# A change to a kernel

A Trainium2 kernel in Tile for eight cores. Each change is traced through the code before it is run; then its result is given, and at the end why.

## The reference

~~~python
import numpy as np
import jax
import jax.numpy as jnp
def _softmax(x, axis=-1):
    return jax.nn.softmax(x, axis=axis)
def _gelu(x):
    return jax.nn.gelu(x, approximate=True)
def _silu(x):
    return jax.nn.silu(x)
def _sigmoid(x):
    return jax.nn.sigmoid(x)
def _layernorm(x, axis=-1, eps=1e-05):
    m = jnp.mean(x, axis=axis, keepdims=True)
    v = jnp.var(x, axis=axis, keepdims=True)
    return (x - m) / jnp.sqrt(v + eps)
def _scatter_add(tgt, idx, src, axis=0):
    return tgt.at[idx].add(src)
def _segment_sum(src, seg, n):
    return jax.ops.segment_sum(src, seg, n)
kernel_name = 'mk_xattn_ffn_d1_seqx_r8_828e6c'
def setup_float32(seed: int=0):
    np.random.seed(seed)
    _w = jnp.asarray
    def _rec_inputs():
        import jax
        import jax.numpy as jnp
        _rk = jax.random.key(0)
        x = 7.22e-05 + 1 * jax.random.normal(jax.random.fold_in(_rk, 1), (64, 128, 128), jnp.float32)
        _lenS = 128 - jax.random.randint(jax.random.fold_in(_rk, 7), (64,), 0, max(1, 128 // 4) + 1, jnp.int32)
        _lenS2 = 77 - jax.random.randint(jax.random.fold_in(_rk, 8), (64,), 0, max(1, 77 // 4) + 1, jnp.int32)
        _ctx_768P = jax.random.normal(jax.random.fold_in(_rk, 11), (64, 16, 96), jnp.float32)
        _ctx_768c = jax.random.dirichlet(jax.random.fold_in(_rk, 511), 0.3 * jnp.ones((16,), jnp.float32), (64, 77))
        _ctx_768t = jnp.einsum('bsk,bkd->bsd', _ctx_768c, _ctx_768P)
        _ctx_768t = _ctx_768t * jax.lax.rsqrt(jnp.mean(jnp.square(_ctx_768t)) + 1e-12) * 0.953939
        ctx_768 = 2.09791e-05 + 1.00001 * (_ctx_768t + 0.3 * jax.random.normal(jax.random.fold_in(_rk, 611), (64, 77, 96), jnp.float32))
        return (x, ctx_768)
    x, ctx_768 = _rec_inputs()
    def _L0_xattn_setup():
        import jax, jax.numpy as jnp
        import numpy as np
        NUM_HEADS = 16
        key = jax.random.key(0)
        ks = jax.random.split(key, 8)
        dim, cond_dim = (128, 96)
        B, N, condN = (4, 256, 128)
        s = lambda k, shp, fan: jax.random.normal(k, shp, dtype=jnp.float32) * fan ** (-0.5)
        return {'x': jax.random.normal(ks[0], (B, N, dim), dtype=jnp.float32), 'cond': jax.random.normal(ks[1], (B, condN, cond_dim), dtype=jnp.float32), 'q_w': s(ks[2], (dim, dim), dim), 'q_b': jnp.zeros((dim,), jnp.float32), 'kv_w': s(ks[3], (cond_dim, 2 * dim), cond_dim), 'kv_b': jnp.zeros((2 * dim,), jnp.float32), 'proj_w': s(ks[4], (dim, dim), dim), 'proj_b': jnp.zeros((dim,), jnp.float32)}
    _L0_xattn_all = _L0_xattn_setup()
    _L0_xattn_in = {k: v for k, v in _L0_xattn_all.items() if k in ('q_w', 'q_b', 'kv_w', 'kv_b', 'proj_w', 'proj_b')}
    del _L0_xattn_all
    def _L0_ffn_setup():
        import jax, jax.numpy as jnp
        import numpy as np
        E = 8
        K = 2
        D = 128
        H = 4 * D
        EPS = 1e-05
        TEMP = 1.5
        key = jax.random.key(0)
        ks = jax.random.split(key, 6)
        B, T = (2, 256)
        x = jax.random.normal(ks[0], (B, T, D), dtype=jnp.float32)
        gamma = jnp.ones((D,), dtype=jnp.float32)
        beta = jnp.zeros((D,), dtype=jnp.float32)
        router_w = jax.random.normal(ks[1], (E, D), dtype=jnp.float32) * 0.02
        W1 = jax.random.normal(ks[2], (E, D, H), dtype=jnp.float32) * 0.02
        W2 = jax.random.normal(ks[3], (E, H, D), dtype=jnp.float32) * 0.02
        return {'x': x, 'gamma': gamma, 'beta': beta, 'router_w': router_w, 'W1': W1, 'W2': W2}
    _L0_ffn_all = _L0_ffn_setup()
    _L0_ffn_in = {k: v for k, v in _L0_ffn_all.items() if k in ('gamma', 'beta', 'router_w', 'W1', 'W2')}
    del _L0_ffn_all
    return {'x': x, 'ctx_768': ctx_768, 'L0_xattn_q_w': _L0_xattn_in['q_w'], 'L0_xattn_q_b': _L0_xattn_in['q_b'], 'L0_xattn_kv_w': _L0_xattn_in['kv_w'], 'L0_xattn_kv_b': _L0_xattn_in['kv_b'], 'L0_xattn_proj_w': _L0_xattn_in['proj_w'], 'L0_xattn_proj_b': _L0_xattn_in['proj_b'], 'L0_ffn_gamma': _L0_ffn_in['gamma'], 'L0_ffn_beta': _L0_ffn_in['beta'], 'L0_ffn_router_w': _L0_ffn_in['router_w'], 'L0_ffn_W1': _L0_ffn_in['W1'], 'L0_ffn_W2': _L0_ffn_in['W2']}
def reference_float32(x, ctx_768, L0_xattn_q_w, L0_xattn_q_b, L0_xattn_kv_w, L0_xattn_kv_b, L0_xattn_proj_w, L0_xattn_proj_b, L0_ffn_gamma, L0_ffn_beta, L0_ffn_router_w, L0_ffn_W1, L0_ffn_W2):
    import jax
    import jax.numpy as jnp
    def _L0_xattn_ref(x, cond, q_w, q_b, kv_w, kv_b, proj_w, proj_b):
        import jax, jax.numpy as jnp
        import numpy as np
        NUM_HEADS = 16
        B, N, C = x.shape
        condN = cond.shape[1]
        H = NUM_HEADS
        hd = C // H
        scale = hd ** (-0.5)
        q = (x @ q_w + q_b).reshape(B, N, H, hd).transpose(0, 2, 1, 3)
        kv = (cond @ kv_w + kv_b).reshape(B, condN, 2, H, hd)
        k = kv[:, :, 0].transpose(0, 2, 1, 3)
        v = kv[:, :, 1].transpose(0, 2, 1, 3)
        attn = jnp.einsum('bhnd,bhmd->bhnm', q * scale, k)
        attn = jax.nn.softmax(attn, axis=-1)
        out = jnp.einsum('bhnm,bhmd->bhnd', attn, v)
        out = out.transpose(0, 2, 1, 3).reshape(B, N, C)
        return out @ proj_w + proj_b
    def _L0_ffn_ref(x, gamma, beta, router_w, W1, W2):
        import jax, jax.numpy as jnp
        import numpy as np
        E = 8
        K = 2
        D = 128
        H = 4 * D
        EPS = 1e-05
        TEMP = 1.5
        res = x
        mu = jnp.mean(x, axis=-1, keepdims=True)
        var = jnp.mean(jnp.square(x - mu), axis=-1, keepdims=True)
        xn = (x - mu) * jax.lax.rsqrt(var + EPS) * gamma + beta
        logits = jnp.einsum('btd,ed->bte', xn, router_w)
        probs = jax.nn.softmax(logits / TEMP, axis=-1)
        w, idx = jax.lax.top_k(probs, K)
        wdense = jnp.sum(jax.nn.one_hot(idx, E, dtype=w.dtype) * w[..., None], axis=-2)
        h = jax.nn.silu(jnp.einsum('btd,edf->betf', xn, W1))
        y = jnp.einsum('betf,efd->betd', h, W2)
        out = jnp.einsum('bte,betd->btd', wdense, y)
        return out + res
    x = x + _L0_xattn_ref(_layernorm(x, axis=-1), ctx_768, L0_xattn_q_w, L0_xattn_q_b, L0_xattn_kv_w, L0_xattn_kv_b, L0_xattn_proj_w, L0_xattn_proj_b)
    x = x + _L0_ffn_ref(_layernorm(x, axis=-1), L0_ffn_gamma, L0_ffn_beta, L0_ffn_router_w, L0_ffn_W1, L0_ffn_W2)
    return x
_drawn_inputs = setup_float32
def setup_float32(seed=0):
    import zlib
    import numpy as np
    out = dict(_drawn_inputs(seed))
    spreads = {'L0_xattn_q_b': (0.0, 0.347),
     'L0_xattn_kv_b': (0.0, 0.1),
     'L0_xattn_proj_b': (0.0, 0.1),
     'L0_ffn_gamma': (1.0, 0.6),
     'L0_ffn_beta': (0.0, 0.8)}
    factors = {'L0_ffn_router_w': 8.0, 'L0_ffn_W1': 8.0, 'L0_ffn_W2': 8.0}
    for name, (base, spread) in spreads.items():
        noise = np.random.default_rng([zlib.crc32(name.encode()), seed]).standard_normal(out[name].shape)
        drawn = base * np.exp(spread * noise) if base else spread * noise
        out[name] = jnp.asarray(drawn.astype(out[name].dtype))
    for name, factor in factors.items():
        out[name] = (out[name] * factor).astype(out[name].dtype)
    return out
def setup_inputs():
    return {k: jnp.asarray(v).astype(jnp.bfloat16) for k, v in setup_float32(0).items()}
def reference(**inputs):
    out = reference_float32(**{k: v.astype(jnp.float32) for k, v in inputs.items()})
    return jax.tree.map(lambda v: v.astype(jnp.bfloat16), out)
~~~

## The kernel

This version passes the check below.

~~~python
import numpy as np
import ml_dtypes
from concourse import mybir, bass
from concourse.libnrt import PhysicalAddress, logical_to_physical_core_id
from concourse.kernels.custom_comms.operand import get_peer_info
SH = ("core_a", "core_b", "hbm")
def input_shard_spec():
    return {"x": (SH, None, None), "ctx_768": (SH, None, None)}
def route_to_rank0(arm, rank):
    base = arm.logical - arm.logical % 8
    src, dst = (PhysicalAddress.from_phys(logical_to_physical_core_id(base + r, arm.node_id_4, trn_type="TRN2"),
                                          node_id=arm.node_id_4) for r in (rank, 0))
    return get_peer_info(src, dst)
def kernel(tc, ins, outs):
    nc = tc.nc
    bf = mybir.dt.bfloat16
    f32 = mybir.dt.float32
    AF = mybir.ActivationFunctionType
    OP = mybir.AluOpType
    AX = mybir.AxisListType
    x, ctx = ins["x"], ins["ctx_768"]
    out = outs[0]
    B, N, D, M, C, H, E, F = 8, 128, 128, 77, 96, 16, 8, 512
    scale = 8.0 ** -0.5
    mk_d = nc.inline_tensor(np.eye(128).astype(ml_dtypes.bfloat16))
    mf_d = nc.inline_tensor(np.eye(128, dtype=np.float32))
    from contextlib import ExitStack
    with ExitStack() as st:
        cp = st.enter_context(tc.sbuf_pool(name="cp", bufs=1))
        wk = st.enter_context(tc.sbuf_pool(name="wk", bufs=2))
        ps = st.enter_context(tc.psum_pool(name="ps", bufs=1))
        ET = mybir.EngineType
        st.enter_context(tc.manual_schedule(engines={ET.PE, ET.Activation, ET.DVE, ET.Pool, ET.SP}))
        def pA(name):
            return ps.tile([128, 2, 512], f32, name=name, tag="A", bufs=3)
        def pS(name, tag, dt=f32):
            return ps.tile([128, 512 if dt == f32 else 1024], dt, name=name, tag=tag, bufs=1)
        xs = cp.tile([128, B, D], bf, name="xs")
        cs = cp.tile([M, B, C], bf, name="cs")
        qw = cp.tile([D, D], bf, name="qw")
        kvw = cp.tile([C + 1, 2 * D], bf, name="kvw")
        cols = cp.tile([128, 3], bf, name="cols")
        idb = cp.tile([128, 128], bf, name="idb")[:]
        idf = cp.tile([128, 128], f32, name="idf")[:]
        qbr = cp.tile([1, D], bf, name="qbr")
        pb = cp.tile([128, D], bf, name="pb")
        pw = cp.tile([D, D], bf, name="pw")
        rw = cp.tile([E, D], bf, name="rw")
        w1 = cp.tile([D, E, F], bf, name="w1")
        w2 = cp.tile([128, E, 4, D], bf, name="w2")
        xr = x[:, :, :].rearrange("b n d -> n b d")
        cr = ctx[:, :, :].rearrange("b m c -> m b c")
        w1r = ins["L0_ffn_W1"][:, :, :].rearrange("e d f -> d e f")
        w2r = ins["L0_ffn_W2"][:, :, :].rearrange("e (c f) d -> f e c d", f=128)
        nc.sync.dma_start(out=xs[:, 0:2], in_=xr[:, 0:2])
        nc.scalar.dma_start(out=cs[:, 0:2], in_=cr[:, 0:2])
        nc.sync.dma_start(out=idb, in_=mk_d[:, :])
        nc.scalar.dma_start(out=kvw[0:C], in_=ins["L0_xattn_kv_w"][:, :])
        nc.sync.dma_start(out=qw[:], in_=ins["L0_xattn_q_w"][:, :])
        nc.gpsimd.dma_start(out=kvw[C:C + 1], in_=ins["L0_xattn_kv_b"][:].unsqueeze(0))
        nc.sync.dma_start(out=xs[:, 2:4], in_=xr[:, 2:4])
        nc.gpsimd.dma_start(out=qbr[:], in_=ins["L0_xattn_q_b"][:].unsqueeze(0))
        nc.sync.dma_start(out=cs[:, 2:8], in_=cr[:, 2:8])
        nc.sync.dma_start(out=xs[:, 4:8], in_=xr[:, 4:8])
        nc.sync.dma_start(out=idf, in_=mf_d[:, :])
        nc.sync.dma_start(out=pw[:], in_=ins["L0_xattn_proj_w"][:, :])
        nc.sync.dma_start(out=pb[:], in_=ins["L0_xattn_proj_b"][:].unsqueeze(0).to_broadcast([128, D]))
        nc.sync.dma_start(out=cols[:, 1:2], in_=ins["L0_ffn_gamma"][:].unsqueeze(1))
        nc.sync.dma_start(out=cols[:, 2:3], in_=ins["L0_ffn_beta"][:].unsqueeze(1))
        nc.sync.dma_start(out=rw[:], in_=ins["L0_ffn_router_w"][:, :])
        for e0 in range(0, E, 4):
            nc.sync.dma_start(out=w1[:, e0:e0 + 4], in_=w1r[:, e0:e0 + 4])
            for e in range(e0, e0 + 4):
                nc.sync.dma_start(out=w2[:, e], in_=w2r[:, e])
        nh = cp.tile([128, 8], f32, name="nh")
        nc.gpsimd.memset(nh[:], -0.5)
        dummy = cp.tile([128, 1], f32, name="dummy")
        nc.scalar.activation(dummy[:], nh[:, 0:1], AF.Exp)
        mx = cp.tile([128, 3, 2, 4, 2, 16], bf, name="mx")
        qwp = cp.tile([D, 2, 4, 2, 16], bf, name="qwp")
        qbp = cp.tile([1, 2, 4, 2, 16], bf, name="qbp")
        one = cp.tile([1, 1], bf, name="one")
        ctxT = cp.tile([C + 1, B * M], bf, name="ctxT")
        v9 = cp.tile([M, B, H, 9], bf, name="v9")
        qbs = cp.tile([128, 2], f32, name="qbs")
        colf = cp.tile([128, 2], f32, name="colf")
        gam, bet = colf[:, 0:1], colf[:, 1:2]
        rwT = cp.tile([D, E], bf, name="rwT")
        xb = cp.tile([128, B, D], f32, name="xb")
        st1 = cp.tile([128, B, 6], f32, name="st1")
        mv1 = cp.tile([128, B, 2], f32, name="mv1")
        r1 = cp.tile([128, B], f32, name="r1")
        xn = cp.tile([128, B, D], bf, name="xn")
        xnT = cp.tile([D, B * N], bf, name="xnT")
        qT = cp.tile([128, 2, B * N], bf, name="qT")
        kb = cp.tile([128, B, 4, M], bf, name="kb")
        kwm = cp.tile([C + 1, 4, D], bf, name="kwm")
        nc.vector.memset(kwm[:], 0.0)
        for j in range(2):
            nc.vector.memset(kwm[C:C + 1].rearrange("c (s j) (g k) -> c s j g k", j=2, k=32)[:, :, j, :, 16 * j + 8], 1.0)
        nc.vector.memset(ctxT[C:C + 1, :], 1.0)
        nc.vector.memset(qwp[:], 0.0)
        nc.vector.memset(qbp[:], 0.0)
        nc.vector.memset(one[:], 1.0)
        nc.vector.memset(v9[:, :, :, 8:9], 1.0)
        nc.vector.memset(mx[:], 0.0)
        def q_pad(dst, src, eng):
            for k in range(2):
                eng.tensor_copy(dst[:, k, :, :, 0:8], src[:].rearrange("d (g s j k) -> d s g j k", g=4, s=2, j=2)[:, k])
        def kwm_build():
            for j in range(4):
                src = kvw[:, 0:D].rearrange("c (g k) -> c g k", g=4)[:, :, 8 * j:8 * j + 8]
                dst = kwm[:, j].rearrange("c (g k) -> c g k", g=4)[:, :, 16 * (j % 2):16 * (j % 2) + 8]
                nc.scalar.copy(dst, src)
        def ln_stats(b0, b1):
            for b in range(b0, b1):
                nc.vector.bn_stats(st1[:, b], xs[:, b])
            for b in range(b0, b1):
                nc.vector.bn_aggr(mv1[:, b], st1[:, b])
            nc.vector.tensor_scalar(r1[:, b0:b1], mv1[:, b0:b1, 1], 1e-5, None, op0=OP.add)
            nc.gpsimd.tensor_tensor(r1[:, b0:b1], r1[:, b0:b1], nh[:, 0:b1 - b0], op=OP.pow)
        def ln_apply(b0, b1, eng):
            for b in range(b0, b1):
                eng.tensor_scalar(xn[:, b], xs[:, b], mv1[:, b, 0:1], r1[:, b:b + 1], op0=OP.subtract, op1=OP.mult)
        def q_t(b0, b1, tag):
            tp = pS("tp", tag, bf)
            for b in range(b0, b1):
                nc.tensor.transpose(tp[:, (b - b0) * 128:(b - b0 + 1) * 128], xn[:, b], idb)
            nc.scalar.copy(xnT[:, b0 * 128:b1 * 128], tp[:, 0:(b1 - b0) * 128])
        def q_bias(tag):
            qbt = pS("qbt", tag)
            for k in range(2):
                nc.tensor.matmul(qbt[:, k:k + 1], lhsT=qbp[:, k].rearrange("o g j k -> o (g j k)"), rhs=one[:], start=True, stop=True)
            nc.vector.tensor_scalar(qbs[:], qbt[:, 0:2], scale, None, op0=OP.mult)
        def q_mm(b0, b1, tag):
            w = (b1 - b0) * 128
            if tag == "A":
                o = [pA("qp")[:, 0, 0:w], pS("qp", "M")[:, 0:w]]
            else:
                t = pS("qp", tag)
                o = [t[:, k * w:(k + 1) * w] for k in range(2)]
            for k in range(2):
                nc.tensor.matmul(o[k], lhsT=qwp[:, k].rearrange("d g j k -> d (g j k)"), rhs=xnT[:, b0 * 128:b1 * 128], start=True, stop=True)
            for k in range(2):
                dst = qT[:, k, b0 * 128:b1 * 128]
                if tag == "A" and k == 1:
                    nc.vector.tensor_scalar(dst, o[k], scale, qbs[:, k:k + 1], op0=OP.mult, op1=OP.add)
                else:
                    nc.scalar.activation(dst, o[k], AF.Identity, bias=qbs[:, k:k + 1], scale=scale)
        def c_t(b0, b1, tag, copy):
            ctp = pS("ctp", tag, bf)
            for b in range(b0, b1):
                nc.tensor.transpose(ctp[0:C, (b - b0) * 78:(b - b0) * 78 + M], cs[:, b], idb[0:M, 0:M])
            copy(ctxT[0:C, b0 * M:b1 * M].rearrange("c (b m) -> c b m", m=M),
                 ctp[0:C, 0:78 * (b1 - b0)].rearrange("c (b m) -> c b m", m=78)[:, :, 0:M])
        def k_mm(b0, b1, copy, js=(0, 2)):
            w = (b1 - b0) * M
            for j0 in js:
                kp = pA("kp")
                for j in range(2):
                    nc.tensor.matmul(kp[:, j, 0:w], lhsT=kwm[:, j0 + j], rhs=ctxT[:, b0 * M:b1 * M], start=True, stop=True)
                copy(kb[:, b0:b1, j0:j0 + 2].rearrange("p b j m -> p j b m"), kp[:, :, 0:w].rearrange("p j (b m) -> p j b m", m=M))
        def k_mm1(b0, b1, j, tag):
            w = (b1 - b0) * M
            kp = pS("kp1", tag)
            nc.tensor.matmul(kp[:, 0:w], lhsT=kwm[:, j], rhs=ctxT[:, b0 * M:b1 * M], start=True, stop=True)
            nc.scalar.copy(kb[:, b0:b1, j], kp[:, 0:w].rearrange("p (b m) -> p b m", m=M))
        def v_mm(b0, b1, tag):
            vp = pS("vp", tag)
            for b in range(b0, b1):
                nc.tensor.matmul(vp[0:M, (b - b0) * 128:(b - b0 + 1) * 128], lhsT=ctxT[:, b * M:(b + 1) * M],
                                 rhs=kvw[:, D:2 * D], start=True, stop=True)
            nc.scalar.copy(v9[:, b0:b1, :, 0:8], vp[0:M, 0:(b1 - b0) * 128].rearrange("m (b h d) -> m b h d", h=H, d=8))
        x1 = cp.tile([128, B, D], f32, name="x1")
        st2 = cp.tile([128, B, 6], f32, name="st2")
        mv2 = cp.tile([128, B, 2], f32, name="mv2")
        va = cp.tile([128, 4, 2, 2], f32, name="va")
        ra = cp.tile([128, 4, 2, 2], f32, name="ra")
        zs = cp.tile([128, B, D], f32, name="zs")
        nm2 = cp.tile([128, 4, 2], f32, name="nm2")
        mr = cp.tile([128, 4, 2], f32, name="mr")
        res = cp.tile([128, B, D], f32, name="res")
        nbf = cp.tile([D, B * N], bf, name="nbf")
        lg = cp.tile([128, B, E], f32, name="lg")
        S_of, nm_of, P_of, O_of, on_of, ot_of, nf_of = {}, {}, {}, {}, {}, {}, {}
        def s_mm(b, u):
            S = pA("S")
            S_of[b, u] = S
            for k in range(2):
                for gg in range(2):
                    g = 2 * u + gg
                    nc.tensor.matmul(S[:, gg, k * 2 * M:(k + 1) * 2 * M], lhsT=qT[32 * g:32 * g + 32, k, b * 128:(b + 1) * 128],
                                     rhs=kb[32 * g:32 * g + 32, b, 2 * k:2 * k + 2].rearrange("p j m -> p (j m)"), start=True, stop=True)
        def s_max(b, u):
            S = S_of[b, u]
            nc.vector.tensor_reduce(mx[:, b % 3, :, 2 * u:2 * u + 2, :, 8].rearrange("p s g j -> p g s j"), S[:, :, 0:4 * M].rearrange("p g (s j m) -> p g s j m", s=2, m=M),
                                    op=OP.max, axis=AX.X, negate=True)
        def nm_t(b):
            S = S_of[b, 1]
            for k in range(2):
                nc.tensor.matmul(S[:, k, 320:448], lhsT=mx[:, b % 3, k].rearrange("p g j k -> p (g j k)"), rhs=idb,
                                 start=True, stop=True)
        def nm_add(b):
            qa = wk.tile([128, 2, 128], bf, name="qa")
            nc.vector.tensor_tensor(qa[:], S_of[b, 1][:, :, 320:448], qT[:, :, b * 128:(b + 1) * 128], op=OP.add)
            nm_of[b] = qa
        def t_mm(b, u):
            T = pA("T")
            qa = nm_of[b]
            for j in range(4):
                for gg in range(2):
                    g = 2 * u + gg
                    nc.tensor.matmul(T[0:M, gg, j * 128:(j + 1) * 128], lhsT=kb[32 * g:32 * g + 32, b, j],
                                     rhs=qa[32 * g:32 * g + 32, j // 2], start=True, stop=True)
            P = wk.tile([M, 2, 512], bf, name="P", bufs=3)
            nc.scalar.activation(P[:], T[0:M], AF.Exp)
            P_of[b, u] = P
        def pv(b, u):
            if b % 2 == 0 and u == 0:
                O_of[b // 2] = pS("O", "O")
            O, P = O_of[b // 2], P_of[b, u]
            for gg in range(2):
                for j in range(4):
                    h = (2 * u + gg) * 4 + j
                    c0 = (b % 2) * 144 + h * 9
                    nc.tensor.matmul(O[:, c0:c0 + 9], lhsT=P[:, gg, j * 128:(j + 1) * 128], rhs=v9[:, b, h],
                                     start=True, stop=True)
        def norm(p):
            Ov = O_of[p][:, 0:288].rearrange("p (h d) -> p h d", d=9)
            rec = wk.tile([128, 2 * H, 1], f32, name="rec")
            nc.vector.reciprocal(rec[:], Ov[:, :, 8:9])
            on = wk.tile([128, 2 * H, 8], bf, name="on")
            nc.vector.tensor_tensor(on[:], Ov[:, :, 0:8], rec[:].to_broadcast([128, 2 * H, 8]), op=OP.mult)
            on_of[p] = on
        def o_t(p, z_of=None):
            tl = pS("otp", "M")
            if z_of is not None:
                z_mm(z_of, tl, 256)
            on = on_of[p][:].rearrange("p h d -> p (h d)")
            for i in range(2):
                nc.tensor.matmul(tl[:, i * 128:(i + 1) * 128], lhsT=on[:, i * 128:(i + 1) * 128], rhs=idb, start=True, stop=True)
            ot = wk.tile([128, 256], bf, name="ot")
            (nc.scalar.copy if p < 3 else nc.vector.tensor_copy)(ot[:], tl[:, 0:256])
            ot_of[p] = ot
            if z_of is not None:
                z_out(z_of, tl, 256)
        def proj(p, z_of=None):
            pr = slice(2 * p, 2 * p + 2)
            pp = pS("pp", "M")
            if z_of is not None:
                z_mm(z_of, pp, 256)
            for i in range(2):
                nc.tensor.matmul(pp[:, i * 128:(i + 1) * 128], lhsT=ot_of[p][:, i * 128:(i + 1) * 128], rhs=pw[:], start=True, stop=True)
            nc.vector.tensor_tensor(x1[:, pr], pp[:, 0:256].rearrange("p (b d) -> p b d", d=D), xb[:, pr], op=OP.add)
            return pp
        def stat2(p):
            for b in (2 * p, 2 * p + 1):
                nc.vector.bn_stats(st2[:, b], x1[:, b])
            for b in (2 * p, 2 * p + 1):
                nc.vector.bn_aggr(mv2[:, b], st2[:, b])
        def rstd2(p):
            pr = slice(2 * p, 2 * p + 2)
            nc.vector.tensor_scalar(va[:, p, :, 0], mv2[:, pr, 1], 1e-5, None, op0=OP.add)
            nc.vector.tensor_scalar(va[:, p, :, 1], mv2[:, pr, 1], 1.0 + 1e-5, 1e-10, op0=OP.mult, op1=OP.add)
            nc.gpsimd.tensor_tensor(ra[:, p].rearrange("p b k -> p (b k)"), va[:, p].rearrange("p b k -> p (b k)"), nh[:, 0:4], op=OP.pow)
            if p < 1:
                nc.gpsimd.tensor_tensor(nm2[:, p], mv2[:, pr, 0], ra[:, p, :, 1], op=OP.mult)
                nc.gpsimd.tensor_scalar(nm2[:, p], nm2[:, p], -1.0, None, op0=OP.mult)
            nc.gpsimd.tensor_tensor(mr[:, p], mv2[:, pr, 0], ra[:, p, :, 0], op=OP.mult)
            nc.gpsimd.tensor_scalar(ra[:, p, :, 0], ra[:, p, :, 0], 1.0, None, op0=OP.add)
            for i in range(2):
                b = 2 * p + i
                nc.gpsimd.tensor_scalar(res[:, b], x1[:, b], ra[:, p, i, 0:1], mr[:, p, i:i + 1], op0=OP.mult, op1=OP.subtract)
        def zscale(p):
            for i in range(2):
                b = 2 * p + i
                if p < 1:
                    nc.scalar.activation(zs[:, b], x1[:, b], AF.Identity, bias=nm2[:, p, i:i + 1], scale=ra[:, p, i, 1:2])
                else:
                    nc.vector.tensor_scalar(zs[:, b], x1[:, b], mv2[:, b, 0:1], ra[:, p, i, 1:2], op0=OP.subtract, op1=OP.mult)
        def z_mm(p, tl, c0):
            for i in range(2):
                nc.tensor.transpose(tl[:, c0 + i * 128:c0 + (i + 1) * 128], zs[:, 2 * p + i], idf)
        def z_out(p, tl, c0):
            nf = wk.tile([128, 256], f32, name="nf")
            nc.vector.tensor_scalar(nf[:], tl[:, c0:c0 + 256], gam, bet, op0=OP.mult, op1=OP.add)
            hi = nbf[:, p * 256:(p + 1) * 256]
            nc.vector.tensor_copy(hi, nf[:])
            lo = wk.tile([128, 256], bf, name="lo")
            nc.gpsimd.tensor_tensor(lo[:], nf[:], hi, op=OP.subtract)
            lo_of[p] = lo
        lo_of = {}
        m8 = cp.tile([128, B, 8], f32, name="m8")
        def logit(p, c0=0, z_of=None):
            tl = pS("lp", "M")
            if z_of is not None:
                z_mm(z_of, tl, 256)
            for i in range(2):
                o = tl[:, c0 + i * E:c0 + (i + 1) * E]
                b = 2 * p + i
                nc.tensor.matmul(o, lhsT=nbf[:, b * 128:(b + 1) * 128], rhs=rwT[:], start=True, stop=False)
                nc.tensor.matmul(o, lhsT=lo_of[p][:, i * 128:(i + 1) * 128], rhs=rwT[:], start=False, stop=True)
            nc.vector.tensor_copy(lg[:, 2 * p:2 * p + 2], tl[:, c0:c0 + 2 * E].rearrange("p (b e) -> p b e", e=E))
            for b in (2 * p, 2 * p + 1):
                nc.vector.max(m8[:, b], lg[:, b])
            if z_of is not None:
                z_out(z_of, tl, 256)
        le = cp.tile([128, B, E], f32, name="le")
        lt = cp.tile([128, 4, E], f32, name="lt")
        sm = cp.tile([128, B, 1], f32, name="sm")
        sel = cp.tile([128, B, E], f32, name="sel")
        wd = cp.tile([128, B, E], f32, name="wd")
        def router_e(g):
            q = slice(4 * g, 4 * g + 4)
            nc.vector.tensor_tensor(le[:, q], lg[:, q], m8[:, q, 0:1].to_broadcast([128, 4, E]), op=OP.subtract)
            nc.scalar.activation(le[:, q], le[:, q], AF.Tanh, scale=0.5 / 1.5)
        def router_w(g):
            q = slice(4 * g, 4 * g + 4)
            nc.vector.tensor_scalar(lt[:], le[:, q], -1.0, 1.0, op0=OP.mult, op1=OP.add)
            nc.vector.reciprocal(lt[:], lt[:])
            nc.vector.scalar_tensor_tensor(le[:, q], le[:, q], 1.0, lt[:], op0=OP.add, op1=OP.mult)
            nc.vector.tensor_tensor(sel[:, q], lg[:, q], m8[:, q, 1:2].to_broadcast([128, 4, E]), op=OP.is_ge)
            nc.vector.tensor_reduce(sm[:, q], le[:, q], op=OP.add, axis=AX.X)
            nc.vector.reciprocal(sm[:, q], sm[:, q])
            nc.vector.tensor_tensor(sel[:, q], sel[:, q], sm[:, q].to_broadcast([128, 4, E]), op=OP.mult)
            nc.vector.tensor_tensor(wd[:, q], le[:, q], sel[:, q], op=OP.mult)
        every = cp.tile([128, B, 8, D], bf, name="every")
        yb = cp.tile([128, B, D], bf, name="yb")
        hs_of = {}
        groups = [(0, 4), (4, 7), (7, 8)]
        def mm1(g, e, c2s=(0, 1)):
            b0, b1 = groups[g]
            w = (b1 - b0) * 128
            if 0 in c2s:
                hs_of[g, e] = wk.tile([128, 4, 512], bf, name="hs", bufs=3)
            hs = hs_of[g, e]
            rhs = nbf[:, b0 * 128:b1 * 128]
            if w == 128:
                hp = pA("hp")
                for c in range(4):
                    nc.tensor.matmul(hp[:, 0, c * 128:(c + 1) * 128], lhsT=w1[:, e, c * 128:(c + 1) * 128], rhs=rhs, start=True, stop=True)
                nc.scalar.activation(hs[:, :, 0:128], hp[:, 0].rearrange("p (c n) -> p c n", c=4), AF.Silu)
                return
            for c2 in c2s:
                hp = pA("hp")
                for c in range(2):
                    nc.tensor.matmul(hp[:, c, 0:w], lhsT=w1[:, e, (2 * c2 + c) * 128:(2 * c2 + c + 1) * 128], rhs=rhs, start=True, stop=True)
                nc.scalar.activation(hs[:, 2 * c2:2 * c2 + 2, 0:w], hp[:, :, 0:w], AF.Silu)
        def mm2(g, e, tag=None):
            b0, b1 = groups[g]
            hs = hs_of[g, e]
            yp = pS("yp", tag or "OM"[e % 2])
            for t in range(b1 - b0):
                for c in range(4):
                    nc.tensor.matmul(yp[:, t * 128:(t + 1) * 128], lhsT=hs[:, c, t * 128:(t + 1) * 128], rhs=w2[:, e, c],
                                     start=(c == 0), stop=(c == 3))
            for t in range(b1 - b0):
                b = b0 + t
                o = res[:, b] if e < E - 1 else yb[:, b]
                nc.vector.scalar_tensor_tensor(o, yp[:, t * 128:(t + 1) * 128], wd[:, b, e:e + 1], res[:, b], op0=OP.mult, op1=OP.add)
        ov = out[:, :, :].rearrange("(r b) n d -> b n r d", r=8)
        def finish(k, b0, b1):
            dst = every[:, b0:b1]
            for arm in tc.SwitchCoreId([ET.Pool], n=256):
                rank = arm.logical % 8
                peer = route_to_rank0(arm, rank)
                for b in range(b0, b1):
                    cc.remote_dma(every[:, b, rank], yb[:, b], remote_sem=cc.sems[k], pid=peer.peer_pid,
                                  routing_id=peer.peer_routing_id, dma_engine_mask=peer.peer_dma_mask)
                if rank == 0:
                    inc = sum(route_to_rank0(arm, r).peer_dma_mask.bit_count() for r in range(8)) * (b1 - b0)
                    cc.wait_inc(cc.sems[k], inc, acquire=[dst])
            for b in range(b0, b1):
                nc.sync.dma_start(out=ov[b], in_=every[:, b])
        V, S, G = nc.vector.tensor_copy, nc.scalar.copy, nc.gpsimd
        G.memset(every[:, 0:2], 0.0)
        ln_stats(0, 2)
        kwm_build()
        c_t(0, 2, "O", V)
        q_pad(qwp, qw, nc.vector)
        q_pad(qbp, qbr, G)
        ln_apply(0, 2, nc.vector)
        q_bias("O")
        k_mm(0, 2, V)
        q_t(0, 2, "M")
        c_t(2, 8, "O", S)
        ln_stats(2, 4)
        q_mm(0, 2, "A")
        G.memset(every[:, 2:4], 0.0)
        s_mm(0, 0)
        s_mm(0, 1)
        ln_apply(2, 4, G)
        s_max(0, 0)
        s_max(0, 1)
        v_mm(0, 2, "M")
        k_mm(2, 8, S, (0,))
        k_mm1(2, 8, 2, "O")
        k_mm1(2, 8, 3, "M")
        nm_t(0)
        nm_add(0)
        s_mm(1, 0)
        s_max(1, 0)
        G.tensor_copy(colf[:], cols[:, 1:3])
        G.memset(every[:, 4:6], 0.0)
        for b in range(B + 1):
            odd = b % 2 == 1
            if b < B:
                t_mm(b, 0)
            if b + 1 < B:
                s_mm(b + 1, 1)
            if b == 0:
                q_t(2, 4, "M")
            if b > 0:
                pv(b - 1, 1)
            if b + 1 < B:
                s_max(b + 1, 1)
            if b == 0:
                q_mm(2, 4, "M")
                ln_stats(4, 6)
                ln_apply(4, 6, G)
            if b == 1:
                q_t(4, 6, "M")
                G.tensor_tensor(xb[:], xs[:], pb[:].unsqueeze(1).to_broadcast([128, B, D]), op=OP.add)
            if b == 2:
                v_mm(5, 8, "M")
            if b == 4:
                q_mm(6, 8, "M")
            if not odd and b >= 2:
                norm(b // 2 - 1)
            if odd and b >= 3:
                pp = proj((b - 3) // 2, 1 if b == 7 else None)
            if b == 5:
                zscale(0)
            if b == 7:
                z_out(1, pp, 256)
            if b < B:
                t_mm(b, 1)
            if b + 1 < B:
                nm_t(b + 1)
                nm_add(b + 1)
            if b + 2 < B:
                s_mm(b + 2, 0)
            if b < B:
                pv(b, 0)
            if b + 2 < B:
                s_max(b + 2, 0)
            if b == 0:
                v_mm(2, 5, "M")
            if b == 1:
                q_mm(4, 6, "M")
                ln_stats(6, 8)
                ln_apply(6, 8, G)
                G.memset(every[:, 6:8], 0.0)
            if 2 <= b < 8 and not odd:
                o_t(b // 2 - 1)
            if b == 3:
                q_t(6, 8, "M")
            if b == 5:
                tl = pS("ztp", "M")
                z_mm(0, tl, 0)
                nc.tensor.matmul(tl[:, 256:256 + E], lhsT=rw[:], rhs=idb[0:E, 0:E], start=True, stop=True)
                nc.vector.tensor_copy(rwT[:], tl[:, 256:256 + E])
                z_out(0, tl, 0)
            if odd and b >= 3:
                stat2((b - 3) // 2)
                rstd2((b - 3) // 2)
            if b == 6:
                zscale(1)
            if b == 7:
                logit(0)
                mm1(0, 0, (0,))
                logit(1)
                mm1(0, 0, (1,))
                router_e(0)
        cc = st.enter_context(tc.collective(replica_groups=[list(range(8))], shared_outs=[every[:]], sems=3))
        mm1(0, 1, (0,))
        zscale(2)
        router_w(0)
        o_t(3)
        mm1(0, 1, (1,))
        mm2(0, 0, "O")
        mm1(0, 2)
        mm2(0, 1, "M")
        mm1(0, 3)
        mm2(0, 2, "O")
        mm1(0, 4)
        pp = proj(3, 2)
        mm2(0, 3, "O")
        z_out(2, pp, 256)
        stat2(3)
        rstd2(3)
        mm1(0, 5)
        mm2(0, 4, "O")
        zscale(3)
        mm1(0, 6)
        mm2(0, 5, "M")
        mm1(0, 7)
        logit(2, 0, z_of=3)
        mm2(0, 6, "O")
        mm1(1, 0)
        logit(3)
        router_e(1)
        router_w(1)
        mm2(0, 7, "O")
        finish(0, 0, 4)
        for e in range(1, E):
            mm1(1, e)
            mm2(1, e - 1)
        mm1(2, 0)
        mm2(1, 7)
        finish(1, 4, 7)
        for e in range(1, E):
            mm1(2, e)
            mm2(2, e - 1)
        mm2(2, 7)
        finish(2, 7, 8)
~~~

## The check

Each version is built for the chip and then run in the instruction-level simulator with its race detector on. The run must end, and the outputs must be finite and agree with the reference within bounds. A version can fail by a data race, a semaphore race, a deadlock, NaN or inf, wrong values, a read of memory that it has not written, or a refusal by the build. The simulator fills memory that was never written with NaN and refuses most reads of bytes that still belong to an earlier tile. Tile gives a tile its slot at its first write; tiles of one tag take their slots in the order in which the code first writes them, while other ready work may be reordered; a deadlock over slots is found when the kernel is built.

## Change 1, to the kernel above

~~~diff
--- before.py
+++ after.py
@@ -72,6 +72,11 @@
             nc.sync.dma_start(out=w1[:, e0:e0 + 4], in_=w1r[:, e0:e0 + 4])
             for e in range(e0, e0 + 4):
                 nc.sync.dma_start(out=w2[:, e], in_=w2r[:, e])
+        every = nc.dram_tensor("every", [8, B, N, D], bf)
+        zt = cp.tile([128, 1, 1024], bf, name="zt")
+        nc.gpsimd.memset(zt[:], 0.0)
+        nc.sync.dma_start(out=every[:, :, :, :].flatten().rearrange("(p c f) -> p c f", p=128, f=1024),
+                          in_=zt[:].to_broadcast([128, 8, 1024]))
         nh = cp.tile([128, 8], f32, name="nh")
         nc.gpsimd.memset(nh[:], -0.5)
         dummy = cp.tile([128, 1], f32, name="dummy")
@@ -256,10 +261,10 @@
         def stat2(p):
             for b in (2 * p, 2 * p + 1):
                 nc.vector.bn_stats(st2[:, b], x1[:, b])
+        def rstd2(p):
+            pr = slice(2 * p, 2 * p + 2)
             for b in (2 * p, 2 * p + 1):
                 nc.vector.bn_aggr(mv2[:, b], st2[:, b])
-        def rstd2(p):
-            pr = slice(2 * p, 2 * p + 2)
             nc.vector.tensor_scalar(va[:, p, :, 0], mv2[:, pr, 1], 1e-5, None, op0=OP.add)
             nc.vector.tensor_scalar(va[:, p, :, 1], mv2[:, pr, 1], 1.0 + 1e-5, 1e-10, op0=OP.mult, op1=OP.add)
             nc.gpsimd.tensor_tensor(ra[:, p].rearrange("p b k -> p (b k)"), va[:, p].rearrange("p b k -> p (b k)"), nh[:, 0:4], op=OP.pow)
@@ -283,9 +288,12 @@
                 nc.tensor.transpose(tl[:, c0 + i * 128:c0 + (i + 1) * 128], zs[:, 2 * p + i], idf)
         def z_out(p, tl, c0):
             nf = wk.tile([128, 256], f32, name="nf")
-            nc.vector.tensor_scalar(nf[:], tl[:, c0:c0 + 256], gam, bet, op0=OP.mult, op1=OP.add)
+            if p < 1:
+                nc.scalar.activation(nf[:], tl[:, c0:c0 + 256], AF.Identity, bias=bet, scale=gam)
+            else:
+                nc.vector.tensor_scalar(nf[:], tl[:, c0:c0 + 256], gam, bet, op0=OP.mult, op1=OP.add)
             hi = nbf[:, p * 256:(p + 1) * 256]
-            nc.vector.tensor_copy(hi, nf[:])
+            (nc.gpsimd if p < 1 else nc.vector).tensor_copy(hi, nf[:])
             lo = wk.tile([128, 256], bf, name="lo")
             nc.gpsimd.tensor_tensor(lo[:], nf[:], hi, op=OP.subtract)
             lo_of[p] = lo
@@ -324,7 +332,6 @@
             nc.vector.reciprocal(sm[:, q], sm[:, q])
             nc.vector.tensor_tensor(sel[:, q], sel[:, q], sm[:, q].to_broadcast([128, 4, E]), op=OP.mult)
             nc.vector.tensor_tensor(wd[:, q], le[:, q], sel[:, q], op=OP.mult)
-        every = cp.tile([128, B, 8, D], bf, name="every")
         yb = cp.tile([128, B, D], bf, name="yb")
         hs_of = {}
         groups = [(0, 4), (4, 7), (7, 8)]
@@ -332,7 +339,7 @@
             b0, b1 = groups[g]
             w = (b1 - b0) * 128
             if 0 in c2s:
-                hs_of[g, e] = wk.tile([128, 4, 512], bf, name="hs", bufs=3)
+                hs_of[g, e] = wk.tile([128, 4, 512], bf, name="hs", bufs=4)
             hs = hs_of[g, e]
             rhs = nbf[:, b0 * 128:b1 * 128]
             if w == 128:
@@ -346,6 +353,15 @@
                 for c in range(2):
                     nc.tensor.matmul(hp[:, c, 0:w], lhsT=w1[:, e, (2 * c2 + c) * 128:(2 * c2 + c + 1) * 128], rhs=rhs, start=True, stop=True)
                 nc.scalar.activation(hs[:, 2 * c2:2 * c2 + 2, 0:w], hp[:, :, 0:w], AF.Silu)
+        def mm1_first():
+            hs = hs_of[0, 0] = wk.tile([128, 4, 512], bf, name="hs", bufs=4)
+            hps = [pA("hp") for _ in range(2)]
+            for p in range(2):
+                for c in range(4):
+                    nc.tensor.matmul(hps[c // 2][:, c % 2, p * 256:(p + 1) * 256], lhsT=w1[:, 0, c * 128:(c + 1) * 128],
+                                     rhs=nbf[:, p * 256:(p + 1) * 256], start=True, stop=True)
+            for c2 in range(2):
+                nc.scalar.activation(hs[:, 2 * c2:2 * c2 + 2], hps[c2][:], AF.Silu)
         def mm2(g, e, tag=None):
             b0, b1 = groups[g]
             hs = hs_of[g, e]
@@ -358,35 +374,33 @@
                 b = b0 + t
                 o = res[:, b] if e < E - 1 else yb[:, b]
                 nc.vector.scalar_tensor_tensor(o, yp[:, t * 128:(t + 1) * 128], wd[:, b, e:e + 1], res[:, b], op0=OP.mult, op1=OP.add)
-        ov = out[:, :, :].rearrange("(r b) n d -> b n r d", r=8)
+        ov = out[:, :, :].rearrange("(r b) n d -> r b (n d)", r=8)
         def finish(k, b0, b1):
             dst = every[:, b0:b1]
             for arm in tc.SwitchCoreId([ET.Pool], n=256):
                 rank = arm.logical % 8
                 peer = route_to_rank0(arm, rank)
                 for b in range(b0, b1):
-                    cc.remote_dma(every[:, b, rank], yb[:, b], remote_sem=cc.sems[k], pid=peer.peer_pid,
+                    cc.remote_dma(every[rank, b], yb[:, b], remote_sem=cc.sems[k], pid=peer.peer_pid,
                                   routing_id=peer.peer_routing_id, dma_engine_mask=peer.peer_dma_mask)
                 if rank == 0:
                     inc = sum(route_to_rank0(arm, r).peer_dma_mask.bit_count() for r in range(8)) * (b1 - b0)
                     cc.wait_inc(cc.sems[k], inc, acquire=[dst])
             for b in range(b0, b1):
-                nc.sync.dma_start(out=ov[b], in_=every[:, b])
+                nc.sync.dma_start(out=ov[:, b], in_=every[:, b].rearrange("r n d -> r (n d)"))
         V, S, G = nc.vector.tensor_copy, nc.scalar.copy, nc.gpsimd
-        G.memset(every[:, 0:2], 0.0)
         ln_stats(0, 2)
         kwm_build()
         c_t(0, 2, "O", V)
         q_pad(qwp, qw, nc.vector)
         q_pad(qbp, qbr, G)
         ln_apply(0, 2, nc.vector)
-        q_bias("O")
         k_mm(0, 2, V)
         q_t(0, 2, "M")
+        q_bias("O")
         c_t(2, 8, "O", S)
         ln_stats(2, 4)
         q_mm(0, 2, "A")
-        G.memset(every[:, 2:4], 0.0)
         s_mm(0, 0)
         s_mm(0, 1)
         ln_apply(2, 4, G)
@@ -401,7 +415,6 @@
         s_mm(1, 0)
         s_max(1, 0)
         G.tensor_copy(colf[:], cols[:, 1:3])
-        G.memset(every[:, 4:6], 0.0)
         for b in range(B + 1):
             odd = b % 2 == 1
             if b < B:
@@ -422,9 +435,11 @@
                 q_t(4, 6, "M")
                 G.tensor_tensor(xb[:], xs[:], pb[:].unsqueeze(1).to_broadcast([128, B, D]), op=OP.add)
             if b == 2:
+                rp = pS("rp", "M")
+                nc.tensor.matmul(rp[:, 0:E], lhsT=rw[:], rhs=idb[0:E, 0:E], start=True, stop=True)
+                nc.scalar.copy(rwT[:], rp[:, 0:E])
+            if b == 4:
                 v_mm(5, 8, "M")
-            if b == 4:
-                q_mm(6, 8, "M")
             if not odd and b >= 2:
                 norm(b // 2 - 1)
             if odd and b >= 3:
@@ -438,6 +453,8 @@
             if b + 1 < B:
                 nm_t(b + 1)
                 nm_add(b + 1)
+            if 4 <= b < 8 and not odd:
+                rstd2(b // 2 - 2)
             if b + 2 < B:
                 s_mm(b + 2, 0)
             if b < B:
@@ -450,29 +467,28 @@
                 q_mm(4, 6, "M")
                 ln_stats(6, 8)
                 ln_apply(6, 8, G)
-                G.memset(every[:, 6:8], 0.0)
             if 2 <= b < 8 and not odd:
                 o_t(b // 2 - 1)
+            if b == 2:
+                q_t(6, 8, "M")
             if b == 3:
-                q_t(6, 8, "M")
+                q_mm(6, 8, "M")
             if b == 5:
                 tl = pS("ztp", "M")
                 z_mm(0, tl, 0)
-                nc.tensor.matmul(tl[:, 256:256 + E], lhsT=rw[:], rhs=idb[0:E, 0:E], start=True, stop=True)
-                nc.vector.tensor_copy(rwT[:], tl[:, 256:256 + E])
                 z_out(0, tl, 0)
             if odd and b >= 3:
                 stat2((b - 3) // 2)
-                rstd2((b - 3) // 2)
+            if b == 7:
+                rstd2(2)
             if b == 6:
                 zscale(1)
             if b == 7:
                 logit(0)
-                mm1(0, 0, (0,))
+                mm1_first()
                 logit(1)
-                mm1(0, 0, (1,))
                 router_e(0)
-        cc = st.enter_context(tc.collective(replica_groups=[list(range(8))], shared_outs=[every[:]], sems=3))
+        cc = st.enter_context(tc.collective(replica_groups=[list(range(8))], shared_outs=[every[:, :, :, :]], sems=3))
         mm1(0, 1, (0,))
         zscale(2)
         router_w(0)
@@ -480,37 +496,39 @@
         mm1(0, 1, (1,))
         mm2(0, 0, "O")
         mm1(0, 2)
-        mm2(0, 1, "M")
+        pp = proj(3, 2)
+        mm2(0, 1, "O")
+        z_out(2, pp, 256)
+        stat2(3)
+        rstd2(3)
         mm1(0, 3)
         mm2(0, 2, "O")
         mm1(0, 4)
-        pp = proj(3, 2)
-        mm2(0, 3, "O")
-        z_out(2, pp, 256)
-        stat2(3)
-        rstd2(3)
+        mm2(0, 3, "M")
+        zscale(3)
         mm1(0, 5)
         mm2(0, 4, "O")
-        zscale(3)
         mm1(0, 6)
-        mm2(0, 5, "M")
+        logit(2, 0, z_of=3)
+        mm2(0, 5, "O")
         mm1(0, 7)
-        logit(2, 0, z_of=3)
-        mm2(0, 6, "O")
-        mm1(1, 0)
         logit(3)
         router_e(1)
+        mm2(0, 6, "O")
         router_w(1)
-        mm2(0, 7, "O")
+        mm1(1, 0)
+        mm2(0, 7, "M")
         finish(0, 0, 4)
         for e in range(1, E):
             mm1(1, e)
             mm2(1, e - 1)
         mm1(2, 0)
+        mm1(2, 1)
         mm2(1, 7)
         finish(1, 4, 7)
-        for e in range(1, E):
+        for e in range(2, E):
             mm1(2, e)
-            mm2(2, e - 1)
+            mm2(2, e - 2)
+        mm2(2, 6)
         mm2(2, 7)
         finish(2, 7, 8)
~~~

### Trace

1. The hunks, in the diff's order:
 - `every` becomes a DRAM tensor `[8, B, N, D]`. A new tile `zt` (2 KiB per partition) is zeroed by Pool, and an SP DMA spreads it over `every`.
 - `bn_aggr` moves from `stat2` to `rstd2`.
 - `z_out(0)` moves its affine step to ScalarE and its cast to Pool.
 - The SBUF `every` goes away. `hs` gets `bufs=4` in both of its allocations.
 - `mm1_first` fills two tag-A tiles in 256-column halves.
 - `finish` writes `every[rank, b]`, and the `ov` view is `[r, b, n*d]`.
 - Four Pool memsets of `every` are removed.
 - `q_bias` moves after `q_t(0, 2)`, and a matmul into `rp` (tag M) makes `rwT` at b=2.
 - `v_mm(5,8)`, `q_mm(6,8)`, `q_t(6,8)`, `rstd2` and the tail's order and O/M tags move.

2. Zero fill: does it cover all of `every`? `every` has 8·8·128·128 = 1,048,576 elements, and `(p c f)` gives 128·8·1024 = 1,048,576. The source is `zt` `[128,1,1024]` broadcast to `[128,8,1024]`. The repeated elements are on the source side, which the Trainium skill allows. Each destination element is named once. `nc.gpsimd.memset(zt[:], 0.0)` precedes it. Every byte of `every` is therefore written on every core, including the cores that receive no remote data but still copy `every` out. This closes.

3. Can a remote write land before the zero fill finishes? The fill is issued on SP near the start, and a DMA's completion is not its issue. `tc.collective(... shared_outs=[every[:, :, :, :]], sems=3)` comes after it in the code and names the whole tensor, so the access history holds the DMA's write before the collective's use. How a peer's readiness is signalled lies inside the collective and is not printed. The removed memsets had no explicit wait of their own.

4. `finish`, first call: the destination `every[rank, b]` is `[128,128]` and the source `yb[:, b]` is `[128,128]` bf16, so the shapes match. Rank 0 waits for the sum of the mask bit counts over 8 ranks, times 4, on `cc.sems[0]`. The calls for (4,7) and (7,8) use factors 3 and 1 on their own semaphores. The counts match 4, 3 and 1 remote DMAs per rank.

5. Does rank 0's read of `every[:, b]`, b in 0..3, meet peers' writes for b=4..6? In the new layout a read is 8 runs of 32 KiB, one per r, and the writes to `every[r, 4]` lie between those runs. The bytes are disjoint: r·8+b differs. A comparison by bounding range would overlap, but the actual accesses do not. `acquire=[dst]` covers `every[:, b0:b1]`, exactly what the SP DMAs then read. The output view `ov[:, b]` is `[8, 16384]`, as is `every[:, b].rearrange("r n d -> r (n d)")`. Row r·8+b of `out` is filled from `every[r, b]`. This closes.

6. `rstd2` order: `stat2(0)` at b=3, `rstd2(0)` at b=4, `zscale(0)` at b=5. `stat2(1)` at b=5, `rstd2(1)` at b=6 before `zscale(1)` at the end of b=6. At b=7 `stat2(2)` is followed at once by `rstd2(2)`, and `zscale(2)` comes after the loop. In the tail `stat2(3)`, `rstd2(3)`, then `zscale(3)` two expert steps later. Is `res` ready? `mm2(0,0)` needs `res[:, 0:4]`, from `rstd2(0)` and `rstd2(1)`. `res[:, 4:8]` is read from `mm2(1,0)` on. All earlier in the code.

7. `z_out(0)`: ScalarE reads PSUM `tl` and writes SBUF `nf` with `bias=bet, scale=gam`, fp32 columns of `colf` written by Pool before the loop. Pool's cast reads SBUF `nf` and writes SBUF `nbf`, so it touches no PSUM. `lo` follows on Pool and reads `hi` on the same partitions, and Tile adds the wait for that read. Legal.

8. `mm1_first`: is the hs activation's whole PSUM operand written? For p=0 and 1 and c=0..3 the target is `hps[c // 2][:, c % 2, p*256:(p+1)*256]`, so each of the four banks gets columns 0..255 and 256..511. Does the second `start=True` spoil the first half? The Trainium skill states that the flag clears bits over the bank, not data, and no matmul accumulates onto those columns. `nbf[:, 0:512]` comes from `z_out(0)` at b=5 and `z_out(1, pp, 256)` at b=7, both before it. Two A tiles are open together out of three; the T and S tiles before them have their last reads earlier in the code (`t_mm(7,1)`'s Exp). No cycle.

9. Tag M, one slot: could a tile be first written before its predecessor's last access in code order?
 - b=2: `rp` (copied at once), `otp`, then `q_t(6,8)`.
 - b=3: `pp`, then `q_mm(6,8)`.
 - b=4: `vp`, `otp`.
 - b=5: `pp`, then `ztp`, whose last read is `z_out(0)`.
 - b=6: `otp`.
 - b=7: `pp` lasts to `z_out(1)`, then `logit(0)`, `logit(1)`.
 - Tail: `o_t(3)`, then `proj(3, 2)`, whose `pp` stays open through `mm2(0,1,"O")` until `z_out(2, pp, 256)`. That `mm2` was moved from "M" to "O", so nothing takes M meanwhile. Next `mm2(0,3,"M")`, `logit(2)`, `logit(3)`, `mm2(0,7,"M")`.
 Each closes before the next.

10. Tag O: `c_t(0,2)`, `q_bias`, `c_t(2,8)`, `kp1`, then the O tiles as before. `norm(3)` at b=8 ends the last one before `mm2(0,0,"O")`. Afterwards yp for e=0,1,2,4,5,6 each ends in its own DVE loop. Group 1 alternates from O after `mm2(0,7,"M")`. No overlap.

11. Moved producers: `q_t(6,8)` at b=2 reads `xn[:, 6:8]`, applied at b=1. `q_mm(6,8)` at b=3 precedes its first reader, `s_mm(6,0)` at b=4. `v_mm(5,8)` at b=4 precedes `pv(5,0)` at b=5; `pv(4, ·)` uses `v_mm(2,5)`. `rwT` at b=2 precedes `logit(0)` at b=7. `q_bias` precedes `q_mm(0, 2, "A")`. All closed.

12. `hs`: at most three are live, for example (1,7), (2,0), (2,1), then (2,0), (2,1), (2,2). Four slots suffice. `lo` has two slots: `lo[2]` follows `logit(0)`; `lo[3]` is written in `logit(2, 0, z_of=3)` after `logit(1)`. `mm1(1,0)` reads `nbf[:, 512:896]`, from `z_out(2)` and `z_out(3)`, both earlier. `logit(3)`, `router_e(1)` and `router_w(1)` precede `mm2(1,0)`. In the last group `mm2(2, e-2)` for e=2..7 covers experts 0..5, then 6 and 7: all eight. Space falls: 16 KiB leaves, 6 KiB comes.

13. Weighing: no printed line gives a cycle, an unwritten read or a lost term. The riskiest new access is the remote write into DRAM `every` against the zero fill and against neighbouring reads. `shared_outs=[every[:, :, :, :]]` and the byte-disjoint indices of `finish` close it, leaving only the collective's unseen treatment of a DRAM target. The forecast is a pass.

Verdict before the run: it passes the check (chance of passing: 77 in 100).

### Result

The version passed the check.

## Why change 1 passed

A near version produced NaN or inf:

~~~text
concourse.bass_interp.WorkerFailure: Worker process crashed during simulation: 2 (exit code 1), 5 (exit code 1), 7 (exit code 1)
Worker 2 raised bass_rust.NonfiniteError: every has 131072 nan elements, 100%
(The other workers' errors are in this exception's `raised`, and on stderr.)
~~~

From that version to this one:

~~~diff
--- before.py
+++ after.py
@@ -73,4 +73,9 @@
             for e in range(e0, e0 + 4):
                 nc.sync.dma_start(out=w2[:, e], in_=w2r[:, e])
+        every = nc.dram_tensor("every", [8, B, N, D], bf)
+        zt = cp.tile([128, 1, 1024], bf, name="zt")
+        nc.gpsimd.memset(zt[:], 0.0)
+        nc.sync.dma_start(out=every[:, :, :, :].flatten().rearrange("(p c f) -> p c f", p=128, f=1024),
+                          in_=zt[:].to_broadcast([128, 8, 1024]))
         nh = cp.tile([128, 8], f32, name="nh")
         nc.gpsimd.memset(nh[:], -0.5)
@@ -328,5 +333,4 @@
             nc.vector.tensor_tensor(sel[:, q], sel[:, q], sm[:, q].to_broadcast([128, 4, E]), op=OP.mult)
             nc.vector.tensor_tensor(wd[:, q], le[:, q], sel[:, q], op=OP.mult)
-        every = nc.dram_tensor("every", [8, B, N, D], bf)
         yb = cp.tile([128, B, D], bf, name="yb")
         hs_of = {}
~~~

The easiest place to break is outside rank 0. In `finish`, every core's SP queue runs `nc.sync.dma_start(out=ov[:, b], in_=every[:, b].rearrange("r n d -> r (n d)"))`, yet the remote sends target only rank 0's `every`. On every other core, only the added SP fill from `zt` writes it. The fill covers 128·8·1024 = 1,048,576 elements, the whole of `[8, 8, 128, 128]`, and it precedes the reads on the same named buffer.

The near version declared the same DRAM `every` without that fill. The message says `every has 131072 nan elements, 100%`, and 8·128·128 = 131,072 is one `every[:, b]` slice, all of it never written. Workers 2, 5 and 7 are listed; which `b` was read is not named, likely the first copy that ran. In the kernel before the change, Pool memsets of the SBUF `every` did this job.

On rank 0, `acquire=[dst]` makes the same copies wait for the counts of all eight ranks' sends, rank 0's own included: 4, 3 and 1 sends per rank on three semaphores. The announcement itself holds no engine.

The deciding rule comes from the check and the message: memory never written holds NaN. The Trainium skill allows the repeated source of the fill. A chip run is not run.

The trace in hindsight. Step 2 decided it: it counted 1,048,576 on both sides and named "the cores that receive no remote data but still copy `every` out", and the crashed workers 2, 5 and 7 are among them.

Step 4 has the counts right but is loose in "Rank 0 waits for the sum of the mask bit counts": `cc.wait_inc` executes nothing there, and later accesses to `dst`, here the SP copies, wait.

Step 3 left open the collective's readiness signalling, which is not printed. The pass settles in the simulator the doubt step 13 left about a DRAM target, and the one about the fill against remote writes; on a chip it is not run.

To carry over. When a buffer filled by remote writes on one core only is moved to DRAM and its memsets are removed, check that every other core that still reads it writes all of it first, and count the fill's elements.
